# A change to a kernel

A Trainium2 kernel in raw Bass. Each change is traced through the code before it is run; then its result is given, and at the end why.

## The inputs

From the reference program:

~~~python
kernel_name = 'mk_decoder_preln_d1_seqx_r8_83f4bb'
~~~

The reference program's inputs, by name, type and shape:

~~~text
x: float32 [64, 64, 128]
ctx_768: float32 [64, 64, 96]
L0_attn_key: float32 [4, 256, 128]
L0_attn_value: float32 [4, 256, 128]
L0_attn_in_proj_weight: float32 [384, 128]
L0_attn_out_proj_weight: float32 [128, 128]
L0_xattn_Wq: float32 [128, 128]
L0_xattn_bq: float32 [128]
L0_xattn_Wk: float32 [96, 128]
L0_xattn_bk: float32 [128]
L0_xattn_Wv: float32 [96, 128]
L0_xattn_bv: float32 [128]
L0_xattn_W1: float32 [128, 256]
L0_xattn_b1: float32 [256]
L0_xattn_W2: float32 [256, 128]
L0_xattn_b2: float32 [128]
L0_ffn_wq: float32 [128, 128]
L0_ffn_wk: float32 [128, 128]
L0_ffn_wv: float32 [128, 128]
L0_ffn_wo: float32 [128, 128]
L0_ffn_w_router: float32 [128, 8]
L0_ffn_wg: float32 [8, 128, 384]
L0_ffn_wu: float32 [8, 128, 384]
L0_ffn_wd: float32 [8, 384, 128]
L0_ffn_g1: float32 [128]
L0_ffn_g2: float32 [128]
~~~

## The kernel

This version passes the check below. Parts that the changes do not touch are left out, as marked.

~~~python
from contextlib import ExitStack
import numpy as np
import concourse.bass as bass
from concourse import mybir
F32 = mybir.dt.float32
BF16 = mybir.dt.bfloat16
I32 = mybir.dt.int32
ALU = mybir.AluOpType
ACT = mybir.ActivationFunctionType
AX = mybir.AxisListType
P = 128
BATCH, SEQ, E, CE = 64, 64, 128, 96
HEADS, D = 16, 8
TOKENS = BATCH * SEQ
TILE, SUB = 512, 4
TILES = TOKENS // TILE
SUBS = TOKENS // P
EXPERTS, HIDDEN = 8, 384
HC = HIDDEN // P
FF = 256
W_GATE, W_UP, W_DOWN = 0, HIDDEN, 2 * HIDDEN
W_ALL = W_DOWN + HC * E
USED = (2 * TOKENS + EXPERTS * (P - 1)) // P
BLOCKS = USED + 1
UNROLL = 8
DUMMIES = USED - 2 * TOKENS // P
REGION = 2 * TOKENS // P
REGION_BITS = 6
assert REGION == 1 << REGION_BITS and REGION > TOKENS // P
TILES_A = 5
FULL = (2 * TILES_A * TILE - EXPERTS * (P - 1) + P - 1) // P
COVERED = (2 * TILES_A * TILE + EXPERTS * (P - 1)) // P
SEGMENTS = 2 * EXPERTS
ROW = E + 2
HELD = 4
SCALE = float(D) ** -0.5
VW = HEADS * (D + 1)
HALF = HEADS // 2
SLOTS = 4
GROUPS = HEADS // SLOTS
ROWS = P // GROUPS
QUARTER = P // 4
BANKS = 4
C_ID, C_ROT, C_LOW, C_COS, C_SIN, C_MASK, C_IOTA, C_BLK = 0, 128, 256, 384, 448, 512, 640, 648
C_ROW = C_BLK + BLOCKS
C_PAD = C_ROW + 2 * SUBS
C_NEXT = C_PAD + EXPERTS + DUMMIES
C_ALL = C_NEXT + SEGMENTS
N_FIRST_LOADS, N_LOADS = 3, 18
MOVED = 2 * SUB * 16
SCALED_FROM = 10
def slot_row(c):
    h, d = divmod(c, D)
    return h // SLOTS * ROWS + d * SLOTS + h % SLOTS
def by_slot(w):
    return w.rearrange("p (g k d) -> p g d k", g=GROUPS, d=D)
def in_slots(w):
    return w.rearrange("p (g d k) -> p g d k", g=GROUPS, d=D)
def constants():
    c = np.zeros((P, C_ALL), np.float32)
    c[:, C_ID:C_ID + P] = np.eye(P)
    half = D // 2
    for o in range(P):
        d = o % D
        if d < half:
            c[slot_row(o + half), C_ROT + slot_row(o)] = -1.0
        else:
            c[slot_row(o - half), C_ROT + slot_row(o)] = 1.0
    c[:, C_LOW:C_LOW + P] = np.triu(np.ones((P, P)), 1)
# ... lines 70 to 72 left out
    c[:, C_COS:C_COS + SEQ] = np.tile(np.repeat(np.cos(emb).T, SLOTS, axis=0), (GROUPS, 1))
    c[:, C_SIN:C_SIN + SEQ] = np.tile(np.repeat(np.sin(emb).T, SLOTS, axis=0), (GROUPS, 1))
# ... lines 75 to 77 left out
    c[:, C_IOTA:C_IOTA + EXPERTS] = np.arange(EXPERTS)
    c[:, C_BLK:C_BLK + BLOCKS] = np.arange(BLOCKS)
    p, sub = np.arange(P)[:, None], np.arange(SUBS)[None, :]
    for k in range(2):
        c[:, C_ROW + k * SUBS:C_ROW + (k + 1) * SUBS] = k * TOKENS + p * SUBS + sub
    c[:, C_NEXT:C_NEXT + SEGMENTS] = REGION
    c[:, C_NEXT + EXPERTS - 1] = REGION - EXPERTS * REGION
    c[:, C_PAD:C_PAD + EXPERTS + DUMMIES] = 2 * TOKENS + P * np.arange(EXPERTS + DUMMIES)[None, :] + p
    return c
SELF, CROSS, ROTARY = range(3)
KINDS = 3
JOBS = sorted(((t, k) for t in range(TILES) for k in range(KINDS)), key=lambda x: 3 * x[0] + 10 * x[1])
N_JOBS = len(JOBS)
TILE_OF, KIND_OF = [t for t, _ in JOBS], [k for _, k in JOBS]
JOB_OF = {x: n for n, x in enumerate(JOBS)}
DISTANCE = 4
assert all(JOB_OF[t, k + 1] - JOB_OF[t, k] >= DISTANCE for t in range(TILES) for k in range(KINDS - 1))
STEPS = {
    2: {SELF: (((), ("st",)), ((), ("ap",)), ((), ("xT",)), ((), ("k",))),
# ... lines 97 to 111 left out
MOVES = ("s0", "s1", "s2", "s3")
CHOICE = ("c0", "c1", "c2")
TABLES_A, TABLES_B = ("ta0", "ta1", "ta2"), ("tb0", "tb1", "tb2", "tb3", "tb4")
NOT_ON_PE = ("st", "ap", "ap3", "st2", "ap2", "pl") + CHOICE + MOVES + TABLES_A + TABLES_B
def steps_at(n, p, place):
    for away in (-3, -2, -1, 1, 2):
        if 0 <= n + away < N_JOBS and not (away == -2 and n == N_JOBS - 1 and p > 0):
            for name in STEPS[away][KIND_OF[n + away]][p][place]:
                yield name, n + away
    if n == N_JOBS - 1 and place == 1 and p < len(TABLES_A):
        yield TABLES_A[p], n
def first_steps():
    for name in ("st", "ap", "xT", "k", "q", "v"):
        yield name, 0
    for name in ("st", "ap", "xT", "k"):
        yield name, 1
LAST = N_JOBS - 1
TAIL_AT = {
# ... lines 130 to 156 left out
def tail_steps(j):
    return TAIL_AT.get(j, ())
# ... lines 159 to 173 left out
X_BANK, TAIL_BANK, Y_BANKS = 0, 1, (2, 3)
class Use:
    def __init__(self, c, bank, turn):
        self.c, self.bank, self.turn = c, bank, turn
    def filled(self):
        return self.c + 1
    def drained(self):
        return self.turn + 1
# ... lines 182 to 184 left out
    def new(key, bank=None):
        bank = len(uses) % BANKS if bank is None else bank
        uses[key] = Use(len(uses), bank, turns[bank])
        turns[bank] += 1
    def steps(items, bank=None):
        for name, n in items:
            if name in ("st", "st2"):
                norms[name, n] = len(norms) + 1
            if name not in NOT_ON_PE:
                new((name, n), bank)
    def exps(n, p):
        for g in range(2):
            new(("tr", n, p, g))
# ... lines 198 to 203 left out
USES, NORMS, TURNS = count_uses()
THIRDS = {m: 0 for m in range(-1, len(NORMS) + 1)}
for (name, n), m in NORMS.items():
    if name == "st" and KIND_OF[n] == ROTARY:
        THIRDS[m] = TILE_OF[n] + 1
def wait(eng, sem, value):
    if value > 0:
        eng.wait_ge(sem, value)
def build(nc, a, out):
    with ExitStack() as ctx:
        _build(nc, ctx, a, out)
def _build(nc, ctx, a, out):
    def sb(name, shape, dt=F32):
        return ctx.enter_context(nc.sbuf_tensor(name, shape, dt))
    def sem(name):
        return ctx.enter_context(nc.semaphore(name))
# ... lines 220 to 255 left out
    hT = sb("hT", [P, TILE])
    qT = [sb(f"qT{r}", [P, TILE]) for r in range(2)]
    kS = [sb(f"kS{r}", [P, TILE]) for r in range(2)]
    room = [sb(f"room{r}", [P, HEADS * TILE]) for r in range(2)]
    xs = [room[0][:, HALF * TILE + t * TILE:HALF * TILE + (t + 1) * TILE].rearrange("p (s e) -> p s e", s=SUB)
          for t in range(TILES)]
    rope = room[1][:, HALF * TILE:(HALF + 4) * TILE].rearrange("p (k t) -> p k t", k=4)
    kbd = [room[r][:, 0:SLOTS * TILE].rearrange("p (h t) -> p h t", h=SLOTS) for r in range(2)]
    vbd = [sb(f"vbd{r}", [P, 2 * SUB * VW]) for r in range(2)]
    shifted = [sb(f"shifted{r}", [P, HEADS, SEQ]) for r in range(2)]
# ... lines 266 to 283 left out
    region_at = sb("region_at", [P, EXPERTS])
    rank = sb("rank", [P, SUB + 1, EXPERTS])
    pad_at = sb("pad_at", [1, EXPERTS], I32)
    counts_i = sb("counts_i", [1, EXPERTS], I32)
    blocks_i = sb("blocks_i", [1, EXPERTS], I32)
    floors = sb("floors", [1, EXPERTS])
    marks = sb("marks", [1, 3, EXPERTS])
    marks_all = marks[:].rearrange("o k e -> o (k e)")
    done_a, covered, total = [marks[:, k, :] for k in range(3)]
    ended = sb("ended", [1, EXPERTS])
    jump = sb("jump", [1, SEGMENTS])
    ends = [sb(f"ends{k}", [1, SEGMENTS]) for k in range(2)]
    expert_at = sb("expert_at", [1, BLOCKS], I32)
    expert_i = sb("expert_i", [1, 2, BLOCKS], I32)
    base_at = sb("base_at", [1, BLOCKS], I32)
    past = sb("past", [1, 2, BLOCKS * EXPERTS + SEGMENTS * EXPERTS])
    past_sum = sb("past_sum", [1, 2, BLOCKS])
    pads = room[0][:, SLOTS * TILE:SLOTS * TILE + (EXPERTS + DUMMIES) * ROW].rearrange("p (k c) -> p k c", c=ROW)
    spare = room[1][:]
    def spare_pair(at, n):
        return [spare[:, at + r * n:at + (r + 1) * n] for r in range(2)]
    xb_at = SLOTS * TILE
    held_at = [xb_at + UNROLL * ROW, 6 * SLOTS * TILE // 2, 6 * SLOTS * TILE // 2 + W_DOWN, UNROLL * P]
    xbT_at = held_at[2] + W_DOWN
    xb = [spare[:, xb_at + r * ROW:xb_at + (r + 1) * ROW] for r in range(UNROLL)]
    yb = [spare[:, r * P:(r + 1) * P] for r in range(UNROLL)]
    xbT = spare_pair(xbT_at, P)
    th, hh = [spare_pair(HALF * TILE + 2 * k * HIDDEN, HIDDEN) for k in range(2)]
    w_held = [spare[:, at:at + W_DOWN] for at in held_at]
    y_both = [spare[:, k * SUBS * E:(k + 1) * SUBS * E].rearrange("p (s e) -> p s e", e=E) for k in range(2)]
    y_pair = [[room[0][:, (2 * b + k) * TILE:(2 * b + k + 1) * TILE].rearrange("p (s e) -> p s e", e=E) for k in range(2)]
              for b in range(2)]
    residual = room[0][:, HALF * TILE:].rearrange("p (s e) -> p s e", e=E)
    moved_dram = nc.dram_tensor("moved_dram", [(EXPERTS * REGION + DUMMIES) * P, ROW], F32).ap()
    y_dram = nc.dram_tensor("y_dram", [2 * TOKENS + (EXPERTS + DUMMIES) * P, E], F32).ap()
    banks = ctx.enter_context(nc.psum_tensor("ps_s", [P, GROUPS, 512], F32))
    ps_s = banks[:, :, 0:SLOTS * SEQ].rearrange("p g (k s) -> p g k s", k=SLOTS)
    ring = [ctx.enter_context(nc.psum_tensor(f"ring{r}", [P, 512], F32)) for r in range(BANKS)]
# ... lines 322 to 331 left out
    setup_drained = sem("setup_drained")
    x_loaded = [sem(f"x_loaded{t}") for t in range(TILES)]
    ctx_loaded = [sem(f"ctx_loaded{r}") for r in range(2)]
    kbd_loaded = [sem(f"kbd_loaded{r}") for r in range(2)]
# ... lines 336 to 365 left out
    y_stored = [sem(f"y_stored{r}") for r in range(UNROLL)]
# ... lines 367 to 370 left out
    PARTS = 8
# ... lines 372 to 375 left out
    def used(*key):
        return USES[key]
    chain = [0]
    def in_turn(dve, ins):
        chain[0] += 1
        ins.then_inc(dve_chain, 1)
        dve.wait_ge(dve_chain, chain[0])
    numbers = const[:, C_IOTA:C_IOTA + EXPERTS].unsqueeze(1).broadcast_to([P, SUB, EXPERTS])
    def per_expert(x):
        return x.unsqueeze(2).broadcast_to([P, SUB, EXPERTS])
# ... lines 386 to 399 left out
    def hot_dve(dve, n):
        V = nc.vector
        in_turn(dve, V.tensor_reduce(first_at[:, 0], keyed[:, 0], AX.X, ALU.min))
        in_turn(dve, V.tensor_tensor(chosen[:, 0], numbers, per_expert(first_at[:, 0]), ALU.is_equal))
        in_turn(dve, V.scalar_tensor_tensor(keyed[:, 1], chosen[:, 0], float(EXPERTS), keyed[:, 1], ALU.mult, ALU.add))
        in_turn(dve, V.tensor_reduce(first_at[:, 1], keyed[:, 1], AX.X, ALU.min))
        in_turn(dve, V.tensor_tensor(chosen[:, 1], numbers, per_expert(first_at[:, 1]), ALU.is_equal))
    def carry_dve(dve, n):
        V, t = nc.vector, TILE_OF[n]
        V.tensor_copy(carried[:, 0, :], region_at[:] if t == 0 else carried[:, SUB, :])
        in_turn(dve, V.tensor_tensor(sel[:], chosen[:, 0], chosen[:, 1], ALU.add))
        for s in range(SUB):
            add = V.tensor_tensor(carried[:, s + 1, :], carried[:, s, :], sel[:, s, :], ALU.add)
            if s < SUB - 1:
                in_turn(dve, add)
            else:
                add.then_inc(sel_ready, 1)
    def place_dve(dve, n):
# ... lines 418 to 424 left out
        V.tensor_copy(pos_i[r][:], pos_f[:])
        rows = const[:, C_ROW:C_ROW + 2 * SUBS].rearrange("p (k s) -> p k s", k=2)[:, :, t * SUB:(t + 1) * SUB]
        V.tensor_copy(moved[r][:].bitcast(I32)[:, :, :, E], rows)
        dve.wait_ge(weight_ready, t + 1)
        in_turn(dve, V.tensor_scalar(wsum[:], w1st[:], 2.0, 2.0, ALU.mult, ALU.add))
        in_turn(dve, V.reciprocal(moved[r][:, 0, :, E + 1], wsum[:]))
        V.tensor_tensor(moved[r][:, 1, :, E + 1], w1st[:], moved[r][:, 0, :, E + 1], ALU.mult).then_inc(rows_known, 1)
    def row_blocks(dve, out, add):
        V = nc.vector
        in_turn(dve, V.tensor_scalar(counts_i[:], rank[0:1, SUB, :], float(add), None, ALU.add))
        in_turn(dve, V.tensor_scalar(blocks_i[:], counts_i[:], 7, None, ALU.logical_shift_right))
        in_turn(dve, V.tensor_copy(out, blocks_i[:]))
        first = const[0:1, C_IOTA:C_IOTA + EXPERTS]
        in_turn(dve, V.scalar_tensor_tensor(out, first, -float(REGION), out, ALU.mult, ALU.add))
    def sums(dve, src, n):
        V, k, b = nc.vector, 1, 0
        while k < n:
            V.tensor_copy(ends[b][:, 0:k], src[:, 0:k])
            in_turn(dve, V.tensor_tensor(ends[b][:, k:n], src[:, k:n], src[:, 0:n - k], ALU.add))
            src, b, k = ends[b], 1 - b, 2 * k
        return src[:, 0:n]
    def passed(dve, at, jumps, j):
        V, n = nc.vector, jumps.shape[1]
        block = const[0:1, C_BLK:C_BLK + j]
        sides = [past[:, k, 0:j * n].rearrange("o (j n) -> o j n", n=n) for k in range(2)]
        def wide(x):
            return x.unsqueeze(1).broadcast_to([1, j, n])
        in_turn(dve, V.tensor_tensor(sides[0], block.unsqueeze(2).broadcast_to([1, j, n]), wide(at), ALU.is_ge))
        in_turn(dve, V.tensor_tensor(sides[1], sides[0], wide(jumps), ALU.mult))
        in_turn(dve, V.reduce_sum(past_sum[:, 0, 0:j], sides[1], AX.X))
        in_turn(dve, V.tensor_tensor(past_sum[:, 1, 0:j], past_sum[:, 0, 0:j], block, ALU.add))
    def table_out(dve, lo, hi):
        V, n = nc.vector, hi - lo
        V.tensor_scalar(base_at[:, lo:hi], past_sum[:, 1, 0:n], float(P), None, ALU.mult)
        in_turn(dve, V.tensor_copy(expert_i[:, 0, 0:n], past_sum[:, 1, 0:n]))
        in_turn(dve, V.tensor_scalar(expert_i[:, 1, 0:n], expert_i[:, 0, 0:n], REGION_BITS, None,
                                     ALU.logical_shift_right))
        V.tensor_scalar(expert_at[:, lo:hi], expert_i[:, 1, 0:n], float(EXPERTS - 1), float(W_ALL),
                        ALU.min, ALU.mult).then_inc(experts_known, 1)
    def table_a_dve(dve, name):
        V = nc.vector
        if name == "ta0":
            row_blocks(dve, floors[:], 0)
            V.tensor_scalar(jump[:, 0:EXPERTS], floors[:], -1.0, float(REGION), ALU.mult, ALU.add)
            sums(dve, floors, EXPERTS)
        elif name == "ta1":
            passed(dve, ends[0][:, 0:EXPERTS], jump[:, 0:EXPERTS], FULL)
            table_out(dve, 0, FULL)
        else:
            in_turn(dve, V.tensor_scalar(ended[:], ends[0][:, 0:EXPERTS], float(FULL), None, ALU.min))
            V.tensor_copy(done_a[:, 0:1], ended[:, 0:1])
            V.tensor_tensor(done_a[:, 1:], ended[:, 1:], ended[:, 0:EXPERTS - 1], ALU.subtract)
            row_blocks(dve, covered, P - 1)
    def table_b_dve(dve, name):
        V, n = nc.vector, USED - FULL
        if name == "tb0":
            V.tensor_copy(pad_at[:], rank[0:1, SUB, :]).then_inc(pads_known, 1)
            row_blocks(dve, total, P - 1)
        elif name == "tb1":
            last = marks_all[:, 3 * EXPERTS - 1:3 * EXPERTS]
            in_turn(dve, V.tensor_tensor(jump[:], marks_all[:, 1:1 + SEGMENTS], marks_all[:, EXPERTS:], ALU.subtract))
            in_turn(dve, V.tensor_scalar(jump[:, SEGMENTS - 1:], last, -1.0, None, ALU.mult))
            in_turn(dve, V.tensor_tensor(jump[:], jump[:], const[0:1, C_NEXT:C_NEXT + SEGMENTS], ALU.add))
            in_turn(dve, V.tensor_tensor(past[:, 0, 0:SEGMENTS], marks_all[:, EXPERTS:], marks_all[:, 0:SEGMENTS],
                                         ALU.subtract))
        elif name == "tb2":
            sums(dve, past[:, 0, 0:SEGMENTS], SEGMENTS)
        elif name == "tb3":
            passed(dve, ends[1][:], jump[:], n)
        else:
            in_turn(dve, V.tensor_tensor(past_sum[:, 1, 0:n], past_sum[:, 1, 0:n],
                                         done_a[:, 0:1].broadcast_to([1, n]), ALU.add))
            table_out(dve, FULL, USED)
    def blocks(step):
        for j in range(USED):
            step(*divmod(j, UNROLL))
    def later(eng, sem_, value):
        if value > 0:
            eng.wait_ge(sem_, value)
    def there(i, c):
        return 0 <= i * UNROLL + c < USED
    g_bank = [banks[:, r, 0:HIDDEN] for r in range(2)]
    u_bank = [banks[:, 2 + r, 0:HIDDEN] for r in range(2)]
    x_bank = ring[X_BANK][:, 0:P]
    y_bank = [ring[b][:, 0:E] for b in Y_BANKS]
    first_load = COVERED + UNROLL - 2
    LOAD_AT = {first_load + 3 * t: t for t in range(TILES_A)}
    ADD_AT = {first_load + 3 * t + 2 + k: (t, k) for t in range(TILES_A) for k in range(2)}
    STORE_AT = {first_load + 3 * t + 5: t for t in range(TILES_A)}
    def y_at(t):
        if t < TILES_A:
            return y_pair[t % 2]
        sl = slice(t * SUB, (t + 1) * SUB)
        return [y_both[k][:, sl, :] for k in range(2)]
    def add_y(dve, t, k):
        V, y, sl = nc.vector, y_at(t), slice(t * SUB, (t + 1) * SUB)
        if k == 0:
            dve.wait_ge(base_ready, t + 1)
            dve.wait_ge(y_loaded[t], 32)
            V.tensor_tensor(y[0], y[0], residual[:, sl, :], ALU.add).then_inc(first_added, 1)
        else:
            dve.wait_ge(first_added, t + 1)
            V.tensor_tensor(residual[:, sl, :], y[0], y[1], ALU.add).then_inc(summed, 1)
    def load_y(eng, t):
        if 2 <= t < TILES_A:
            eng.wait_ge(summed, t - 1)
        for k in range(2):
            y_k = y_dram[k * TOKENS:(k + 1) * TOKENS].rearrange("(p s) e -> p s e", p=P)
            eng.dma_start(y_at(t)[k], y_k[:, t * SUB:(t + 1) * SUB, :]).then_inc(y_loaded[t], 16)
    def store_out(eng, t):
        eng.wait_ge(summed, t + 1)
        eng.dma_start(out_t[t], residual[:, t * SUB:(t + 1) * SUB, :]).then_inc(stored, 16)
    def experts_sp(sp):
        def store_pads():
            sp.wait_ge(pads_known, 1)
            for e in range(EXPERTS):
                at = sp.value_load(pad_at[0:1, e:e + 1], min_val=0, max_val=(EXPERTS * REGION - 1) * P)
                sp.dma_start(moved_dram[bass.ds(at, P), :], pads[:, e, :]).then_inc(pads_stored, 16)
        sp.wait_ge(experts_known, 1)
        for r in range(2):
            sp.wait_ge(rows_moved[r], MOVED * ((TILES_A + 1 - r) // 2))
        for j in range(USED):
            r = j % UNROLL
            if j == FULL:
                store_pads()
                sp.wait_ge(experts_known, 2)
                for k in range(2):
                    sp.wait_ge(rows_moved[k], MOVED * TILES // 2)
                sp.wait_ge(pads_stored, 16 * (EXPERTS + DUMMIES))
            if j >= UNROLL:
                sp.wait_ge(y_stored[r], 16 * (j // UNROLL))
            at = sp.value_load(base_at[0:1, j:j + 1], min_val=0, max_val=(EXPERTS * REGION + DUMMIES - 1) * P)
            sp.dma_start(xb[r], moved_dram[bass.ds(at, P), :]).then_inc(xb_loaded[r], 16)
        for r in range(UNROLL):
            sp.wait_ge(y_stored[r], 16 * ((USED - r + UNROLL - 1) // UNROLL))
        for t in range(TILES_A, TILES):
            load_y(sp, t)
        for t in range(TILES):
            if t not in [STORE_AT[j] for j in STORE_AT if j < USED]:
                store_out(sp, t)
        sp.wait_ge(stored, 16 * TILES)
    def experts_pool(pool, steps):
        G = nc.gpsimd
        steps(tail_steps(-1))
        for j in range(USED):
            r = j % UNROLL
            pool.wait_ge(y_copied, j + 1)
            G.indirect_dma_start(out=y_dram, in_=yb[r], in_offset=None,
                                 out_offset=bass.IndirectOffsetOnAxis(ap=xb[r].bitcast(I32)[:, E:E + 1], axis=0))\
             .then_inc(y_stored[r], 16)
            steps(tail_steps(j))
    def experts_pe(pe, steps):
# ... lines 577 to 579 left out
        def expert(i, c):
            j = i * UNROLL + c
            at = expert_at[0:1, j:j + 1]
            if j == FULL:
                pe.wait_ge(experts_known, 2)
            return pe.value_load(at, min_val=0, max_val=(EXPERTS - 1) * W_ALL)
        def weights(at, column, n):
            span = (EXPERTS - 1) * W_ALL + n
            return w_exp[:].rearrange("p x c -> p (x c)")[:, column:column + span][:, bass.ds(at, n)]
        def rows_T(i, c):
            r = c % UNROLL
            pe.wait_ge(xb_loaded[r], (i + c // UNROLL) * 16 + 16)
            later(pe, xbT_copied, i * UNROLL + c)
            nc.tensor.transpose(x_bank, xb[r][:, 0:E], ident).then_inc(xbT_filled, 1)
        def gate_up(i, c):
            j, r = i * UNROLL + c, c % 2
            pe.wait_ge(xbT_copied, j + 1)
            pe.wait_ge(w_copied, j + 1)
            later(pe, h_ready, j - 1)
            for bank, column in ((g_bank, W_GATE), (u_bank, W_UP)):
                for k in range(HC):
                    w = w_held[c % HELD][:, column + k * P:column + (k + 1) * P]
                    last = mm(bank[r][:, k * P:(k + 1) * P], w, xbT[r], start=True, stop=True)
            last.then_inc(gu_filled, 1)
        def down(i, c, e):
            j, r = i * UNROLL + c, c % 2
            pe.wait_ge(h_ready, j + 1)
            later(pe, y_copied, j - 1)
            for k in range(HC):
                last = mm(y_bank[r], hh[r][:, k * P:(k + 1) * P], weights(e, W_DOWN + k * E, E),
                          start=(k == 0), stop=(k == HC - 1))
            last.then_inc(y_filled, 1)
# ... lines 612 to 617 left out
        def step(i, c):
            e = expert(i, c)
            if there(i, c + 3):
                rows_T(i, c + 3)
            if there(i, c + 2):
                gate_up(i, c + 2)
            down(i, c, e)
            steps(tail_steps(i * UNROLL + c))
        blocks(step)
    def experts_act(act, steps):
        def hold_weights(i, c):
            j = i * UNROLL + c
            at = expert_at[0:1, j:j + 1]
            if j == FULL:
                act.wait_ge(experts_known, 2)
            e = act.value_load(at, min_val=0, max_val=(EXPERTS - 1) * W_ALL)
            span = (EXPERTS - 1) * W_ALL + W_DOWN
            w = w_exp[:].rearrange("p x c -> p (x c)")[:, 0:span][:, bass.ds(e, W_DOWN)]
            later(act, gu_filled, j - HELD + 1)
            nc.scalar.activation(w_held[c % HELD], w, ACT.Copy).then_inc(w_copied, 1)
        def rows_out(i, c):
            j = i * UNROLL + c
            act.wait_ge(xbT_filled, j + 1)
            later(act, gu_filled, j - 1)
            nc.scalar.activation(xbT[c % 2], x_bank, ACT.Copy).then_inc(xbT_copied, 1)
        def tanh(i, c):
            j, r = i * UNROLL + c, c % 2
            act.wait_ge(gu_filled, j + 1)
            later(act, h_ready, j - 1)
            nc.scalar.activation(th[r], g_bank[r], ACT.Tanh, scale=0.5).then_inc(tanh_ready, 1)
# ... lines 648 to 657 left out
        def step(i, c):
            if there(i, c + 3):
                rows_out(i, c + 3)
                hold_weights(i, c + 3)
            if there(i, c + 2):
                tanh(i, c + 2)
            j = i * UNROLL + c
            if j in LOAD_AT:
                for r in range(UNROLL):
                    act.wait_ge(y_stored[r], 16 * ((COVERED - r + UNROLL - 1) // UNROLL))
                load_y(act, LOAD_AT[j])
            if j in STORE_AT:
                store_out(act, STORE_AT[j])
            steps(tail_steps(i * UNROLL + c))
        blocks(step)
    def experts_dve(dve, steps):
        V = nc.vector
        def gate(i, c):
            j, r = i * UNROLL + c, c % 2
            dve.wait_ge(tanh_ready, j + 1)
            V.scalar_tensor_tensor(th[r], th[r], 1.0, g_bank[r], ALU.add, ALU.mult).then_inc(gated, 1)
            later(dve, y_filled, j - 1)
            dve.wait_ge(gated, j + 1)
            V.tensor_tensor(hh[r], th[r], u_bank[r], ALU.mult).then_inc(h_ready, 1)
        def copy_y(i, c):
            r = c % UNROLL
            dve.wait_ge(y_filled, i * UNROLL + c + 1)
            later(dve, y_stored[r], (i + c // UNROLL) * 16)
            V.tensor_scalar(yb[r], y_bank[c % 2], xb[r][:, E + 1:E + 2], None, ALU.mult).then_inc(y_copied, 1)
        gate(0, 0)
        gate(0, 1)
        steps(tail_steps(-1))
        def step(i, c):
            if there(i, c + 2):
                gate(i, c + 2)
            copy_y(i, c)
            if i * UNROLL + c in ADD_AT:
                add_y(dve, *ADD_AT[i * UNROLL + c])
            steps(tail_steps(i * UNROLL + c))
        blocks(step)
    def combine_dve(dve):
        for t in range(TILES_A, TILES):
            for k in range(2):
                add_y(dve, t, k)
    block = ctx.enter_context(nc.Block())
    x_t = a["x"].rearrange("b q e -> (b q) e").rearrange("(t s p) e -> t p s e", s=SUB, p=P)
    c_t = a["ctx_768"].rearrange("b q e -> (b q) e").rearrange("(t s p) e -> t p s e", s=SUB, p=P)
    out_t = out.rearrange("b q e -> (b q) e").rearrange("(t s p) e -> t p s e", s=SUB, p=P)
    def column(name, lo=0):
        return a[name][lo:lo + P].rearrange("(p o) -> p o", o=1)
    def nothing(n, p):
        pass
    @block.sync
    def _(sp):
        def load_x(t):
            sp.dma_start(xs[t], x_t[t]).then_inc(x_loaded[t], 16)
        def load_ctx(t):
            if t >= 2:
                sp.wait_ge(ring_filled, used("cT", JOB_OF[t - 2, CROSS]).filled())
            sp.dma_start(cin[t % 2][:], c_t[t]).then_inc(ctx_loaded[t % 2], 16)
        first = [(w_given[:, 0:3, :], a["L0_attn_in_proj_weight"].rearrange("(k p) e -> p k e", p=P)),
                 (const[:], a["const"]), (w_given[:, 3, :], a["L0_attn_out_proj_weight"])]
        assert len(first) == N_FIRST_LOADS
        load_x(0)
        for dst, src in first:
# ... lines 723 to 751 left out
        def store_dummies():
            sp.wait_ge(pads_ready, 1)
            for k in range(DUMMIES):
                rows = (EXPERTS * REGION + k) * P
                sp.dma_start(moved_dram[rows:rows + P, :], pads[:, EXPERTS + k, :]).then_inc(pads_stored, 16)
        def load_experts():
            sp.dma_start(w_exp[:, :, W_GATE:W_UP], a["L0_ffn_wg"].rearrange("x p h -> p x h"))\
              .then_inc(experts_loaded, 16)
            sp.dma_start(w_exp[:, :, W_UP:W_DOWN], a["L0_ffn_wu"].rearrange("x p h -> p x h"))\
              .then_inc(experts_loaded, 16)
            for k in range(HC):
                sp.dma_start(w_exp[:, :, W_DOWN + k * E:W_DOWN + (k + 1) * E],
                             a["L0_ffn_wd"][:, k * P:(k + 1) * P, :].rearrange("x p e -> p x e"))\
                  .then_inc(experts_loaded, 16)
# ... lines 766 to 783 left out
    def _(pe):
        mm = nc.tensor.matmul
        setup = banks[:, 2, :].rearrange("p (k c) -> p k c", c=P)
        def setup_first():
            pe.wait_ge(first_loaded, 16 * N_FIRST_LOADS)
            for k in range(4):
                last = nc.tensor.transpose(setup[:, k, :], w_given[:, k, :], ident)
            last.then_inc(setup_filled, 1)
            pe.wait_ge(setup_drained, 1)
        def setup_rotated():
# ... lines 794 to 804 left out
            pe.wait_ge(setup_drained, 3)
        def transposes(ps_g, src, rows=P):
            for s in range(SUB):
                last = nc.tensor.transpose(ps_g[0:rows, s * P:(s + 1) * P], src[:, s, :], ident)
            return last
        def values(ps_g, src, w):
            halves = w.rearrange("p (k q d) -> p q k d", q=2, d=D)
            for b in range(2 * SUB):
                for q in range(2):
                    o = ps_g[SEQ * q:SEQ * q + SEQ, b * SEQ:(b + 1) * SEQ].rearrange("p (k d) -> p k d", d=D)
                    last = mm(o, src[:, b * SEQ:(b + 1) * SEQ], halves[:, q], start=True, stop=True)
            return last
        def drained(u):
            pe.wait_ge(ring_drained[u.bank], u.drained())
        def free(u):
            wait(pe, ring_drained[u.bank], u.drained() - 1)
        def use(name, n):
# ... lines 822 to 841 left out
            elif name == "rk":
                pe.wait_ge(sel_ready, t + 1)
                pe.wait_ge(pool_const, 2)
            else:
                drained(used("cT" if kind == CROSS and name != "q" else "xT", n))
            free(u)
            if name == "xT":
# ... lines 849 to 855 left out
            elif name == "wo":
                w = w_a[:, 3, :] if kind == SELF else w_f[:, 5, :]
                for s in range(SUB):
                    last = mm(ps_g[:, s * P:(s + 1) * P], oT[:, s * P:(s + 1) * P], w, start=True, stop=True)
# ... lines 860 to 869 left out
                    last = mm(ps_g[:, s * EXPERTS:(s + 1) * EXPERTS], hT[:, s * P:(s + 1) * P], w_r[:],
                              start=True, stop=True)
            elif name == "rk":
                rank = ps_g[:, 0:SUB * EXPERTS].rearrange("p (s e) -> p s e", s=SUB)
                mm(rank, const[:, C_LOW:C_LOW + P], sel[:], start=True, stop=False)
                last = mm(rank, ones[:], carried[:, 0:SUB, :], start=False, stop=True)
                if t in (TILES_A - 1, TILES - 1):
                    last = mm(ps_g[:, SUB * EXPERTS:(SUB + 1) * EXPERTS], ones[:], carried[:, SUB, :],
                              start=True, stop=True)
            elif name == "v":
                src, w = {SELF: (xT, w_a[:, 2, :]), CROSS: (cT, w_x[0:CE, 2, :]), ROTARY: (xT, w_f[:, 2, :])}[kind]
                last = values(ps_g, src, w)
            else:
                w = {(SELF, "q"): w_a[:, 0, :], (SELF, "k"): w_a[:, 1, :], (CROSS, "q"): w_xqk[:, 0, :],
                     (CROSS, "k"): w_xqk[0:CE, 1, :], (ROTARY, "q"): w_f[:, 0, :], (ROTARY, "k"): w_f[:, 1, :],
                     (ROTARY, "qr"): w_f[:, 3, :], (ROTARY, "kr"): w_f[:, 4, :]}[kind, name]
                last = mm(ps_g[:], w, (cT if kind == CROSS and name == "k" else xT)[:], start=True, stop=True)
            last.then_inc(ring_filled, 1)
        def scores(n, p):
# ... lines 889 to 891 left out
            if causal:
                for quarter in range(4):
                    out_rows = slice(QUARTER * quarter, QUARTER * quarter + QUARTER)
                    for g in range(GROUPS):
                        some = slice(QUARTER * g, QUARTER * g + QUARTER)
                        mm(ps_s[out_rows, g], identb[some, some],
                           maskb[some, quarter % 2].unsqueeze(1).broadcast_to([QUARTER, SLOTS, SEQ]),
                           start=True, stop=False)
            if p == 0:
                pe.wait_ge(kbd_loaded[r], 16 * SLOTS * (n // 2 + 1))
                if KIND_OF[n] == ROTARY:
                    pe.wait_ge(q_rotated, TILE_OF[n] + 1)
                else:
                    drained(used("q", n))
            for b in range(2):
                tok = (2 * p + b) * SEQ
                for g in range(GROUPS):
                    some = slice(ROWS * g, ROWS * g + ROWS)
                    last = mm(ps_s[SEQ * b:SEQ * b + SEQ, g], qT[r][some, tok:tok + SEQ], kbd[r][some, :, tok:tok + SEQ],
                              start=not causal, stop=True)
            last.then_inc(scores_ready, 1)
        def transpose_scores(n, p):
            pe.wait_ge(centered, n * SUB + p + 1)
            flat = shifted[p % 2][:].rearrange("p h k -> p (h k)")
            for g in range(2):
                u = used("tr", n, p, g)
                free(u)
                for k in range(4):
                    c = (4 * g + k) * P
                    last = nc.tensor.transpose(ring[u.bank][:, k * P:(k + 1) * P], flat[:, c:c + P], ident)
                last.then_inc(ring_filled, 1)
# ... lines 923 to 937 left out
        def steps(items):
            for name, n in items:
                use(name, n)
# ... lines 941 to 950 left out
    def _(act):
# ... lines 952 to 966 left out
        def apply(n):
            m, t, kind = NORMS["st", n], TILE_OF[n], KIND_OF[n]
            act.wait_ge(factors_ready, m)
            r = m % 2
            for s in range(SUB):
                bias = shift[r][:, 1 if kind == ROTARY else 0, s:s + 1]
                scale = (rboth if kind == ROTARY else rstd)[r][:, s:s + 1]
                last = nc.scalar.activation(xh[:, s, :], xs[t][:, s, :], ACT.Identity, bias=bias, scale=scale)
            last.then_inc(normed, 1)
        def apply_third(n):
            m, t = NORMS["st", n], TILE_OF[n]
            r = m % 2
            for s in range(SUB):
                last = nc.scalar.activation(fres[t % 4][:, s, :], xs[t][:, s, :], ACT.Identity,
                                            bias=shift[r][:, 0, s:s + 1], scale=rstd[r][:, s:s + 1])
            last.then_inc(third_rows, 1)
        def apply_rms(n):
            m, t = NORMS["st2", n], TILE_OF[n]
            act.wait_ge(factors_ready, m)
            wait(act, rows_moved[t % 2], MOVED * (t // 2))
            for s in range(SUB):
                last = nc.scalar.activation(hn[t % 2][:, s, :], hres[:, s, :], ACT.Copy, scale=rstd[m % 2][:, s:s + 1])
            last.then_inc(normed, 1)
        def values_out(u, n):
            act.wait_ge(ring_filled, u.filled())
            v = vbd[n % 2][:].rearrange("p (k c) -> p k c", c=2 * (D + 1))
            ps = ring[u.bank][:].rearrange("p (k c) -> p k c", c=D)
            for q in range(2):
                rows = slice(SEQ * q, SEQ * q + SEQ)
                last = nc.scalar.activation(v[rows, :, q * (D + 1):q * (D + 1) + D], ps[rows], ACT.Copy)
            last.then_inc(ring_drained[u.bank], 1)
        def use(name, n):
# ... lines 999 to 1005 left out
            elif name in ("lg", "rk"):
# ... lines 1007 to 1009 left out
                    wait(act, sel_ready, t)
                    act.wait_ge(ring_filled, u.filled())
                    nc.scalar.activation(logits[:], ps[:, 0:SUB, :], ACT.Copy).then_inc(ring_drained[u.bank], 1)
                else:
                    wait(act, rows_known, t)
                    act.wait_ge(ring_filled, u.filled())
                    rows = SUB + 1 if t in (TILES_A - 1, TILES - 1) else SUB
                    nc.scalar.activation(rank[:, 0:rows, :], ps[:, 0:rows, :], ACT.Copy)\
                      .then_inc(ring_drained[u.bank], 1)
                    act.wait_ge(gap_ready, t + 1)
                    nc.scalar.activation(w1st[:], gap[:], ACT.Exp).then_inc(weight_ready, 1)
            if name in MOVES + CHOICE + TABLES_A + TABLES_B or name in ("pl", "st", "ap", "ap3", "st2", "ap2", "wo", "ff", "lg", "rk", "qr", "kr") or (kind == ROTARY and name in ("q", "k")):
                return
            u = used(name, n)
            if name == "v":
                values_out(u, n)
                return
            if name == "k":
                wait(act, kbd_loaded[r], 16 * SLOTS * (n // 2))
# ... lines 1029 to 1043 left out
            elif name == "q":
                ins = (nc.scalar.activation(qT[r][:], ps_g[:], ACT.Identity, bias=bias_qk[:, 0:1]) if kind == CROSS
                       else nc.scalar.activation(qT[r][:], ps_g[:], ACT.Copy))
            elif name == "k":
                ins = (nc.scalar.activation(kS[r][:], ps_g[:], ACT.Identity, bias=bias_qk[:, 1:2]) if kind == CROSS
                       else nc.scalar.activation(kS[r][:], ps_g[:], ACT.Copy))
            ins.then_inc(ring_drained[u.bank], 1)
        def steps(items):
            for name, n in items:
                use(name, n)
# ... lines 1054 to 1078 left out
    def _(dve):
        V = nc.vector
        def shift_scores(n, p):
            pair = n * SUB + p
            dve.wait_ge(scores_ready, pair + 1)
            V.reduce_max(rmax[p % 2][:].rearrange("p (g k) -> p g k", g=GROUPS), ps_s, AX.X).then_inc(rmax_ready, 1)
            if pair >= 2:
                dve.wait_ge(ring_filled, used("tr", *divmod(pair - 2, SUB), 1).filled())
            dve.wait_ge(rmax_ready, pair + 1)
            V.tensor_tensor(shifted[p % 2][:].rearrange("p (g k) s -> p g k s", g=GROUPS), ps_s,
                            rmax[p % 2][:].rearrange("p (g k) -> p g k", g=GROUPS).unsqueeze(3)
                            .broadcast_to([P, GROUPS, SLOTS, SEQ]), ALU.subtract)\
             .then_inc(centered, 1)
        def normalise(n, p):
            r, u = n % 2, used("att", n, p)
            dve.wait_ge(ring_filled, u.filled())
            o = ring[u.bank][:, 0:VW].rearrange("p (h c) -> p h c", h=HEADS)
            V.reciprocal(rden[p % 2][:], o[:, :, D]).then_inc(rden_ready, 1)
            dve.wait_ge(rden_ready, n * SUB + p + 1)
            V.tensor_tensor(att[r][:, p, :].rearrange("p (h d) -> p h d", h=HEADS), o[:, :, 0:D],
                            rden[p % 2][:].unsqueeze(2).broadcast_to([P, HEADS, D]), ALU.mult)\
             .then_inc(ring_drained[u.bank], 1)
        def stats_of(m, src):
            wait(dve, mv_ready, m - 1)
            for s in range(SUB):
                last = V.bn_stats(stats[:, s, :], src[:, s, :])
            last.then_inc(stats_ready, 1)
            wait(dve, factors_ready, m - 2)
            dve.wait_ge(stats_ready, m)
            for s in range(SUB):
                last = V.bn_aggr(mv[m % 2][:, s, :], stats[:, s, :])
            last.then_inc(mv_ready, 1)
        def table(c):
            return const[:, c:c + SEQ].unsqueeze(1).broadcast_to([P, 2 * SUB, SEQ])
        def by_seq(ap):
            return ap.rearrange("p (b q) -> p b q", q=SEQ)
# ... lines 1115 to 1162 left out
        def steps(items):
            for name, n in items:
                use(name, n)
# ... lines 1166 to 1192 left out
    def _(pool):
        G = nc.gpsimd
# ... lines 1195 to 1201 left out
        def step(out_, x, y, op, last=None):
            wait(pool, pool_step, count[0])
            ins = G.tensor_tensor(out_, x, y, op)
            ins.then_inc(pool_step, 1)
            count[0] = count[0] + 1
            if last is not None:
                pool.wait_ge(pool_step, count[0])
                pool.sem_inc(last, 1)
# ... lines 1210 to 1227 left out
        def rms(m):
            r = m % 2
            var, mean = mv[r][:, :, 1], mv[r][:, :, 0]
            pool.wait_ge(mv_ready, m)
            wait(pool, normed, m - 2)
            wait(pool, third_rows, THIRDS[m - 2])
            step(pt[:, 0, :], mean, mean, ALU.mult)
            step(pt[:, 1, :], pt[:, 0, :], var, ALU.add)
            step(pt[:, 2, :], pt[:, 1, :], eps6, ALU.add)
            step(rstd[r][:], pt[:, 2, :], neg_half, ALU.pow, factors_ready)
# ... lines 1238 to 1268 left out
        def steps(items):
            for name, n in items:
                use(name, n)
# ... lines 1272 to 1294 left out
INPUTS = ["x", "ctx_768", "L0_attn_in_proj_weight", "L0_attn_out_proj_weight",
# ... lines 1296 to 1299 left out
def kernel(**inputs):
# ... lines 1301 to 1307 left out
    args = {n[3:]: nc.dram_tensor(n, v.shape, _mybir.dt.from_np(v.dtype), kind="ExternalInput").ap()
            for n, v in arrays.items()}
    out = nc.dram_tensor("out", (BATCH, SEQ, E), F32, kind="ExternalOutput").ap()
# ... lines 1311 to 1314 left out
~~~

## The check

Each version is built for the chip and then run in the instruction-level simulator with its race detector on. The run must end, and the outputs must be finite and agree with the reference within bounds. A version can fail by a data race, a semaphore race, a deadlock, NaN or inf, wrong values, a read of memory that it has not written, or a refusal by the build. The simulator fills memory that was never written with NaN and refuses most reads of bytes that still belong to an earlier tile. The race detector takes semaphore waits and drains, with what follows from them, as order. Queue order serves between TensorE's matmuls and transposes, except in the row-tile case below; on another engine it does not order a compute instruction's write after an earlier compute instruction's read, whatever the distance. It also counts as data races, when nothing orders them, two engines on one PSUM bank and 32-partition quadrant, reads included; two matmuls from different row tiles of one tiling mode into one bank and quadrant; and two Pool instructions in which different Q7 cores both read or both write the same 16 partitions, the cores being counted from each operand's start partition. A wait on an engine's compute instruction covers its earlier compute instructions. Most reads of SBUF or PSUM bytes last written under another tensor's name are refused, padding included.

## Change 1, to the kernel above

~~~diff
--- before.py
+++ after.py
@@ -29,8 +29,9 @@
 assert REGION == 1 << REGION_BITS and REGION > TOKENS // P
 TILES_A = 5
 FULL = (2 * TILES_A * TILE - EXPERTS * (P - 1) + P - 1) // P
-COVERED = (2 * TILES_A * TILE + EXPERTS * (P - 1)) // P
-SEGMENTS = 2 * EXPERTS
+COVERED = [(2 * (t + 1) * TILE + EXPERTS * (P - 1)) // P for t in range(TOKENS // TILE)]
+COUNTED = range(TILES_A - 1, TOKENS // TILE)
+SEGMENTS = len(COUNTED) * EXPERTS
 ROW = E + 2
 HELD = 4
 SCALE = float(D) ** -0.5
@@ -81,7 +82,7 @@
     for k in range(2):
         c[:, C_ROW + k * SUBS:C_ROW + (k + 1) * SUBS] = k * TOKENS + p * SUBS + sub
     c[:, C_NEXT:C_NEXT + SEGMENTS] = REGION
-    c[:, C_NEXT + EXPERTS - 1] = REGION - EXPERTS * REGION
+    c[:, C_NEXT + EXPERTS - 1:C_NEXT + SEGMENTS - 1:EXPERTS] = REGION - EXPERTS * REGION
     c[:, C_PAD:C_PAD + EXPERTS + DUMMIES] = 2 * TOKENS + P * np.arange(EXPERTS + DUMMIES)[None, :] + p
     return c
 SELF, CROSS, ROTARY = range(3)
@@ -287,16 +288,17 @@
     counts_i = sb("counts_i", [1, EXPERTS], I32)
     blocks_i = sb("blocks_i", [1, EXPERTS], I32)
     floors = sb("floors", [1, EXPERTS])
-    marks = sb("marks", [1, 3, EXPERTS])
+    marks = sb("marks", [1, len(COUNTED) + 1, EXPERTS])
     marks_all = marks[:].rearrange("o k e -> o (k e)")
-    done_a, covered, total = [marks[:, k, :] for k in range(3)]
+    done_a = marks[:, 0, :]
+    covered = {t: marks[:, k + 1, :] for k, t in enumerate(COUNTED)}
     ended = sb("ended", [1, EXPERTS])
     jump = sb("jump", [1, SEGMENTS])
     ends = [sb(f"ends{k}", [1, SEGMENTS]) for k in range(2)]
     expert_at = sb("expert_at", [1, BLOCKS], I32)
     expert_i = sb("expert_i", [1, 2, BLOCKS], I32)
     base_at = sb("base_at", [1, BLOCKS], I32)
-    past = sb("past", [1, 2, BLOCKS * EXPERTS + SEGMENTS * EXPERTS])
+    past = sb("past", [1, 2, (USED - FULL) * SEGMENTS])
     past_sum = sb("past_sum", [1, 2, BLOCKS])
     pads = room[0][:, SLOTS * TILE:SLOTS * TILE + (EXPERTS + DUMMIES) * ROW].rearrange("p (k c) -> p k c", c=ROW)
     spare = room[1][:]
@@ -310,7 +312,6 @@
     xbT = spare_pair(xbT_at, P)
     th, hh = [spare_pair(HALF * TILE + 2 * k * HIDDEN, HIDDEN) for k in range(2)]
     w_held = [spare[:, at:at + W_DOWN] for at in held_at]
-    y_both = [spare[:, k * SUBS * E:(k + 1) * SUBS * E].rearrange("p (s e) -> p s e", e=E) for k in range(2)]
     y_pair = [[room[0][:, (2 * b + k) * TILE:(2 * b + k + 1) * TILE].rearrange("p (s e) -> p s e", e=E) for k in range(2)]
               for b in range(2)]
     residual = room[0][:, HALF * TILE:].rearrange("p (s e) -> p s e", e=E)
@@ -429,6 +430,8 @@
         in_turn(dve, V.tensor_scalar(wsum[:], w1st[:], 2.0, 2.0, ALU.mult, ALU.add))
         in_turn(dve, V.reciprocal(moved[r][:, 0, :, E + 1], wsum[:]))
         V.tensor_tensor(moved[r][:, 1, :, E + 1], w1st[:], moved[r][:, 0, :, E + 1], ALU.mult).then_inc(rows_known, 1)
+        if TILES_A <= t < (TILES - 1):
+            row_blocks(dve, covered[t], P - 1)
     def row_blocks(dve, out, add):
         V = nc.vector
         in_turn(dve, V.tensor_scalar(counts_i[:], rank[0:1, SUB, :], float(add), None, ALU.add))
@@ -474,14 +477,14 @@
             in_turn(dve, V.tensor_scalar(ended[:], ends[0][:, 0:EXPERTS], float(FULL), None, ALU.min))
             V.tensor_copy(done_a[:, 0:1], ended[:, 0:1])
             V.tensor_tensor(done_a[:, 1:], ended[:, 1:], ended[:, 0:EXPERTS - 1], ALU.subtract)
-            row_blocks(dve, covered, P - 1)
+            row_blocks(dve, covered[TILES_A - 1], P - 1)
     def table_b_dve(dve, name):
         V, n = nc.vector, USED - FULL
         if name == "tb0":
             V.tensor_copy(pad_at[:], rank[0:1, SUB, :]).then_inc(pads_known, 1)
-            row_blocks(dve, total, P - 1)
+            row_blocks(dve, covered[(TILES - 1)], P - 1)
         elif name == "tb1":
-            last = marks_all[:, 3 * EXPERTS - 1:3 * EXPERTS]
+            last = marks_all[:, EXPERTS + SEGMENTS - 1:EXPERTS + SEGMENTS]
             in_turn(dve, V.tensor_tensor(jump[:], marks_all[:, 1:1 + SEGMENTS], marks_all[:, EXPERTS:], ALU.subtract))
             in_turn(dve, V.tensor_scalar(jump[:, SEGMENTS - 1:], last, -1.0, None, ALU.mult))
             in_turn(dve, V.tensor_tensor(jump[:], jump[:], const[0:1, C_NEXT:C_NEXT + SEGMENTS], ALU.add))
@@ -490,7 +493,7 @@
         elif name == "tb2":
             sums(dve, past[:, 0, 0:SEGMENTS], SEGMENTS)
         elif name == "tb3":
-            passed(dve, ends[1][:], jump[:], n)
+            passed(dve, ends[0][:], jump[:], n)
         else:
             in_turn(dve, V.tensor_tensor(past_sum[:, 1, 0:n], past_sum[:, 1, 0:n],
                                          done_a[:, 0:1].broadcast_to([1, n]), ALU.add))
@@ -507,15 +510,13 @@
     u_bank = [banks[:, 2 + r, 0:HIDDEN] for r in range(2)]
     x_bank = ring[X_BANK][:, 0:P]
     y_bank = [ring[b][:, 0:E] for b in Y_BANKS]
-    first_load = COVERED + UNROLL - 2
-    LOAD_AT = {first_load + 3 * t: t for t in range(TILES_A)}
-    ADD_AT = {first_load + 3 * t + 2 + k: (t, k) for t in range(TILES_A) for k in range(2)}
-    STORE_AT = {first_load + 3 * t + 5: t for t in range(TILES_A)}
+    LOADS = (51, 54, 57, 60, 62, 64, 67)
+    LOAD_AT = {j: t for t, j in enumerate(LOADS)}
+    ADD_AT = {j + 2 + k: (t, k) for t, j in enumerate(LOADS) for k in range(2)}
+    STORE_AT = {j + 5: t for t, j in enumerate(LOADS) if j + 5 < USED}
+    assert all(j >= COVERED[max(t, TILES_A - 1)] + 4 for t, j in enumerate(LOADS))
     def y_at(t):
-        if t < TILES_A:
-            return y_pair[t % 2]
-        sl = slice(t * SUB, (t + 1) * SUB)
-        return [y_both[k][:, sl, :] for k in range(2)]
+        return y_pair[t % 2]
     def add_y(dve, t, k):
         V, y, sl = nc.vector, y_at(t), slice(t * SUB, (t + 1) * SUB)
         if k == 0:
@@ -525,10 +526,10 @@
         else:
             dve.wait_ge(first_added, t + 1)
             V.tensor_tensor(residual[:, sl, :], y[0], y[1], ALU.add).then_inc(summed, 1)
-    def load_y(eng, t):
-        if 2 <= t < TILES_A:
+    def load_y(eng, t, choices=range(2)):
+        if t >= 2:
             eng.wait_ge(summed, t - 1)
-        for k in range(2):
+        for k in choices:
             y_k = y_dram[k * TOKENS:(k + 1) * TOKENS].rearrange("(p s) e -> p s e", p=P)
             eng.dma_start(y_at(t)[k], y_k[:, t * SUB:(t + 1) * SUB, :]).then_inc(y_loaded[t], 16)
     def store_out(eng, t):
@@ -557,11 +558,8 @@
             sp.dma_start(xb[r], moved_dram[bass.ds(at, P), :]).then_inc(xb_loaded[r], 16)
         for r in range(UNROLL):
             sp.wait_ge(y_stored[r], 16 * ((USED - r + UNROLL - 1) // UNROLL))
-        for t in range(TILES_A, TILES):
-            load_y(sp, t)
-        for t in range(TILES):
-            if t not in [STORE_AT[j] for j in STORE_AT if j < USED]:
-                store_out(sp, t)
+        load_y(sp, (TILES - 1), (0,))
+        store_out(sp, (TILES - 1))
         sp.wait_ge(stored, 16 * TILES)
     def experts_pool(pool, steps):
         G = nc.gpsimd
@@ -664,12 +662,16 @@
             j = i * UNROLL + c
             if j in LOAD_AT:
                 for r in range(UNROLL):
-                    act.wait_ge(y_stored[r], 16 * ((COVERED - r + UNROLL - 1) // UNROLL))
+                    act.wait_ge(y_stored[r], 16 * ((COVERED[max(LOAD_AT[j], TILES_A - 1)] - r + UNROLL - 1) // UNROLL))
                 load_y(act, LOAD_AT[j])
             if j in STORE_AT:
                 store_out(act, STORE_AT[j])
             steps(tail_steps(i * UNROLL + c))
         blocks(step)
+        for r in range(UNROLL):
+            act.wait_ge(y_stored[r], 16 * ((USED - r + UNROLL - 1) // UNROLL))
+        load_y(act, (TILES - 1), (1,))
+        store_out(act, (TILES - 1) - 1)
     def experts_dve(dve, steps):
         V = nc.vector
         def gate(i, c):
@@ -696,9 +698,8 @@
             steps(tail_steps(i * UNROLL + c))
         blocks(step)
     def combine_dve(dve):
-        for t in range(TILES_A, TILES):
-            for k in range(2):
-                add_y(dve, t, k)
+        for k in range(2):
+            add_y(dve, (TILES - 1), k)
     block = ctx.enter_context(nc.Block())
     x_t = a["x"].rearrange("b q e -> (b q) e").rearrange("(t s p) e -> t p s e", s=SUB, p=P)
     c_t = a["ctx_768"].rearrange("b q e -> (b q) e").rearrange("(t s p) e -> t p s e", s=SUB, p=P)
@@ -873,7 +874,7 @@
                 rank = ps_g[:, 0:SUB * EXPERTS].rearrange("p (s e) -> p s e", s=SUB)
                 mm(rank, const[:, C_LOW:C_LOW + P], sel[:], start=True, stop=False)
                 last = mm(rank, ones[:], carried[:, 0:SUB, :], start=False, stop=True)
-                if t in (TILES_A - 1, TILES - 1):
+                if t in COUNTED:
                     last = mm(ps_g[:, SUB * EXPERTS:(SUB + 1) * EXPERTS], ones[:], carried[:, SUB, :],
                               start=True, stop=True)
             elif name == "v":
@@ -1013,7 +1014,7 @@
                 else:
                     wait(act, rows_known, t)
                     act.wait_ge(ring_filled, u.filled())
-                    rows = SUB + 1 if t in (TILES_A - 1, TILES - 1) else SUB
+                    rows = SUB + 1 if t in COUNTED else SUB
                     nc.scalar.activation(rank[:, 0:rows, :], ps[:, 0:rows, :], ACT.Copy)\
                       .then_inc(ring_drained[u.bank], 1)
                     act.wait_ge(gap_ready, t + 1)
~~~

### Trace

1. Hunks in order.
 - Constants: `COVERED` becomes a list, `COUNTED = range(4, 8)`, `SEGMENTS` goes from 16 to 32, so `C_ALL` grows by 16 columns.
 - `C_NEXT`: the wrap constant is now strided.
 - Buffers: `marks` [1,5,8], a `covered` dict, `past` [1,2,1216]; `jump` and `ends` have 32 columns. The view `y_both` goes.
 - `place_dve`: `row_blocks` for tiles 5 and 6.
 - `ta2`, `tb0`, `tb1`, `tb3`: new mark names, and `ends[0]` in place of `ends[1]`.
 - `LOADS`, `LOAD_AT`, `ADD_AT`, `STORE_AT`: tiles 0 to 6 are combined inside the block loop.
 - `y_at`, `load_y`, SP tail, ACT tail, `combine_dve`: only tile 7's loads and adds, and the stores of tiles 6 and 7, remain at the end, the loads split between SP and ACT.
 - PE and ACT `rk`: a fifth row of `rank` for tiles 4 to 7.

2. Numbers. `USED` = 9208//128 = 71, `FULL` = 4231//128 = 33, `DUMMIES` = 7. `COVERED[4..7]` = 47, 55, 63, 71. The assert needs 51 or more for tiles 0 to 4 (51 is the lowest), 59 for tile 5 (64), and 67 for tile 6 (67). It holds.

3. Marks and jumps. Segment s = (group k, expert e) runs from `marks_all[s]` to `marks_all[s + 8]`. The step to the next segment is 64 + marks_all[s+1] - marks_all[s+8], or 64 - 512 in place of 64 when e = 7 wraps to 0. The slice `C_NEXT + 7 : C_NEXT + 31 : 8` covers 7, 15 and 23, the three wraps. Segment 31 keeps 64, and `jump[:, SEGMENTS - 1:]` becomes -last before the constant is added: 64 - last, the start of the dummy region. `last` is column 39 of 40. Slices 1:33 and 8:40 are both 32 wide. Closed.

4. Does `sums` end in `ends[0]`? With n = 32: k=1 writes ends[0], 2 writes ends[1], 4 ends[0], 8 ends[1], 16 ends[0]; k=32 stops. The result is in `ends[0]`, which `tb3` now reads. With n = 8 it also ends in `ends[0]`, as `ta1` reads. The unchained copy in each round is followed by a chained op whose wait covers it. Closed.

5. `passed` in tb3: j = 38, n = 32, so 1216 elements, exactly the new `past`. `ta1` takes 33*8 = 264. `tb2` reads `past[:, 0, 0:32]` before `tb3` overwrites it, with `in_turn` between. SBUF growth is about 4.4 KiB per partition (4096 for `past`, 64 each for `const`, `marks`, `jump`, 128 for `ends`). Many allocations are left out, so no total can be formed; this stays a residual risk.

6. Fifth row of `rank`. For t = 5 and 6 PE adds a `start=True, stop=True` matmul into columns 32:40 of the same bank. The PSUM page of the Trainium skill says `first_mm` clears bits and not data, and the rank group is already finished, so its sums stay. It becomes `last`, so `ring_filled` covers it, and ACT's copy of 5 rows reads written bytes. `carried[:, SUB]` is written by the add that raises `sel_ready`, which PE waits for.

7. `row_blocks` in `place_dve`: is the read of `rank[0:1, SUB, :]` ordered after ACT's write? `dve.wait_ge(weight_ready, t + 1)` waits on the Exp after the rank copy on ACT; a wait on a compute instruction covers earlier compute instructions of that engine. Closed.

8. Is that read ordered before ACT's next write of `rank`? The increment of `rows_known` sits on the instruction before `row_blocks`, so `wait(act, rows_known, t)` alone does not cover it. ACT also waits `ring_filled` for rk(t+1), which follows PE's `pe.wait_ge(sel_ready, t + 1)` for that later tile, raised by `carry_dve` of t+1. `row_blocks` chains every op, so its read is complete before DVE goes on. The path closes if place(t) precedes carry(t+1) on DVE. `chosen` is a single buffer that `hot_dve` of t+1 overwrites and that a placement of tile t has to use, which points to that order. `place_dve` and the tail table are partly left out, so it is not proven.

9. `ta0` and `ta2` read `rank` row SUB of tile 4, and rk(5) now overwrites that row. The table steps run in the last job at p = 0..2. Tile 5 is job N-3, whose steps at `away == -2` with p > 0 are moved out of the last job into the tail. So rk(5) belongs after `ta2` if it sits among those; the table `STEPS` is left out. If carry(5) follows `ta2` on DVE, the path of step 8 orders it. Likely, with some doubt.

10. Are the marks for 5 and 6 written before `tb1`? `tb0` reads the tile 7 rank, so places 5 and 6 precede it, each write in turn. All five rows of `marks` are written: done_a and covered[4] in `ta2`, 5 and 6 in place, 7 in `tb0`.

11. Enough blocks stored before each load? The sum of ceilings after tile t is at most `COVERED[t]`; the segments are walked tile group by tile group. For t = 5 the waits are 7 stores on r = 0..6 and 6 on r = 7: 55 blocks. Store j on `y_stored[r]` follows the xb load, which waits for the earlier store on r, so the counts are not mixed. Closed.

12. ACT stalls against DVE. Loads at 51, 54, 57, 60, 62, 64, 67; adds at (53,54), (56,57), (59,60), (62,63), (64,65), (66,67), (69,70), no key repeated. Load t=5 at ACT step 64 waits summed >= 4, add (3,1) at DVE step 63; that needs tanh(65) and rows_out(66), both done in ACT step 63. Load 6 at 67 needs DVE step 65. Load 4 at 62 needs DVE step 60. Stores at 56, 59, 62, 65, 67, 69 need adds two steps earlier. No cycle. Adds 5 and 6 also wait `base_ready` 6 and 7; its producer is left out, though SP already needs every tile's moves before block 33.

13. `y_pair` reuse: load t waits `summed >= t - 1`, that is add (t-2, 1), the last reader of the pair. For tile 7 SP and ACT both wait summed >= 6. Each adds 16 to `y_loaded[7]`, and DVE waits for 32, both complete. `y_pair` ends at column 2048, below `pads`; `residual` starts at 4096. Closed.

14. Final counts: `first_added` reaches 7 in the loop and 8 in `combine_dve`, likewise `summed`. Stores: tiles 0 to 5 in the loop, 6 on ACT, 7 on SP, making 16*8 as SP waits. ACT's last store waits summed >= 7, reached at DVE step 70, with no dependence on SP's final wait. Closed.

15. Weighing. No printed line gives a certain fault. The riskiest new access is `row_blocks` reading `rank` after `rows_known`, closed by the `sel_ready` to `ring_filled` path given the DVE order of place and carry. Next come the overwrite by rk(5) against `ta2`, and the unformed space sum. The forecast is a pass; a data race would be the likeliest failure.

Verdict before the run: it passes the check (chance of passing: 80 in 100).

### Result

The version passed the check.

## Why change 1 passed

A near version failed with a data race:

~~~text
RaceCondition: Single-core race (core 0)
WRITE(room1) without proper synchronization with prior op READ(room1) that updates y_stored4 to 128, but this WRITE only waited on y_stored4 >= 112. The current op is SDMA packets on HWDGE queue of Activation (qActDynamicHW) engines 0,1,2,3,4,5,6,7,8,9,10,11,12,13,14,15 (#13 on engine 0).
Prior Instruction I-18533 :  PL DMACopy out=[dt.float32@y_dram_set:[[128, 10112], [1, 128]]] in=[dt.float32@room1_set+512:[[8192, 128], [1, 128]], dt.int32@room1_set+2696:[[8192, 128], [1, 1]], R[Pool_last_index_18531]] queue=qPoolDynamic mode=Copy oob_is_err=True cce_op=AluOpType.bypass single_packet=False ant_dge_precooked=False  update:S[y_stored4]+=16
[cut]
~~~

From that version to this one:

~~~diff
--- before.py
+++ after.py
@@ -313,5 +313,4 @@
     th, hh = [spare_pair(HALF * TILE + 2 * k * HIDDEN, HIDDEN) for k in range(2)]
     w_held = [spare[:, at:at + W_DOWN] for at in held_at]
-    y_both = [spare[:, k * SUBS * E:(k + 1) * SUBS * E].rearrange("p (s e) -> p s e", e=E) for k in range(2)]
     y_pair = [[room[0][:, (2 * b + k) * TILE:(2 * b + k + 1) * TILE].rearrange("p (s e) -> p s e", e=E) for k in range(2)]
               for b in range(2)]
@@ -518,8 +517,5 @@
     assert all(j >= COVERED[max(t, TILES_A - 1)] + 4 for t, j in enumerate(LOADS))
     def y_at(t):
-        if t < TILES_A:
-            return y_pair[t % 2]
-        sl = slice(t * SUB, (t + 1) * SUB)
-        return [y_both[k][:, sl, :] for k in range(2)]
+        return y_pair[t % 2]
     def add_y(dve, t, k):
         V, y, sl = nc.vector, y_at(t), slice(t * SUB, (t + 1) * SUB)
@@ -532,5 +528,5 @@
             V.tensor_tensor(residual[:, sl, :], y[0], y[1], ALU.add).then_inc(summed, 1)
     def load_y(eng, t, choices=range(2)):
-        if 2 <= t < TILES_A:
+        if t >= 2:
             eng.wait_ge(summed, t - 1)
         for k in choices:
~~~

The easiest place to break is where tiles 5 and 6 land, because `load_y` now runs inside the block loop while `spare` (room1) is still in use. The passing version's `return y_pair[t % 2]` puts every tile in room0 columns 0 to 2047, below `pads` at 2048. `if t >= 2:` with `eng.wait_ge(summed, t - 1)` keeps each pair until its last reader has finished.

The near version sent tiles from `TILES_A` on to `y_both` in room1. Tile 5's first half is columns 2560 to 3071, and `xb` fills 2048 to 3087. The message's prior read is block 60's scatter: data at +512 (`yb[4]`), index at +2696 (`xb[4]`, 2568 + 128). Only the index overlaps. That scatter takes `y_stored4` to 128, while `COVERED[5]` = 55 asks for 7 stores, 112. The load is therefore most likely tile 5's. The wait covers the rows tile 5 needs, not the last reader of its destination.

In the kernel before the change, SP issued the `y_both` loads only after every `y_stored` wait up to `USED`, which protected them. The message decides the case. The Trainium skill gives the basis: a dependent DMA needs the first one's full completion count, and a shared queue is no substitute.

On a chip. No chip run of this version is shown, and a pass in the simulator leaves that open.

The trace in hindsight. The forecast was right. Step 13 decided it: `y_pair` ends at 2048, and `summed` guards its reuse. It does not mention that the dropped `y_both` overlapped live `xb` columns.

One detail is loose. Step 12: "that needs tanh(65) and rows_out(66)". Before `down` of block 63, PE needs `xbT_copied` of 66, which is `rows_out` of block 65, issued in ACT step 62; `rows_out(66)` is needed only because it stands ahead of `tanh(65)` in ACT step 63. The no-cycle finding stands. In step 5 the listed terms sum to 4416 bytes, which is 4.3 KiB and not 4.4.

Steps 8 and 9 rest on left-out `place_dve`, `STEPS` and tail lines, and step 5 on an unformed space total. The pass settles in the simulator the `rank` order and the overwrite by rk(5), and it settles the space doubt. Step 15 ranked `rank` first instead of the load destinations.

To carry over. When loads move from after a loop into it, check every live buffer that aliases their destination: a semaphore count that proves the source rows ready need not cover the last reader of the destination.
